# A change to a kernel

A Trainium2 kernel in raw Bass. Each change is traced through the code before it is run; then its result is given, and at the end why.

## The inputs

From the reference program:

~~~python
kernel_name = 'mk_early_fusion_d2_tok_img1024_r4_89ab06'
~~~

The reference program's inputs, by name, type and shape:

~~~text
x: float32 [8, 3, 256, 256]
txt: float32 [8, 128, 256]
L0_tok_scharr: float32 [2, 1, 3, 3]
L0_attn_W_Q: float32 [256, 256]
L0_attn_W_K: float32 [256, 256]
L0_attn_W_V: float32 [256, 256]
L0_attn_W_K_prime: float32 [256, 256]
L0_attn_W_O: float32 [256, 256]
L0_attn_alpha: float32 []
L0_ffn_w_gate: float32 [704, 256]
L0_ffn_w_up: float32 [704, 256]
L0_ffn_w_down: float32 [256, 704]
L1_attn_W_emb: float32 [2048, 256]
L1_attn_W_anchor: float32 [64, 64]
L1_attn_W_out: float32 [256, 1024]
L1_attn_b_out: float32 [256]
L1_ffn_w1s: float32 [256, 1024]
L1_ffn_w2s: float32 [256, 1024]
L1_ffn_w3s: float32 [1024, 256]
L1_ffn_W1: float32 [8, 256, 1024]
L1_ffn_W2: float32 [8, 256, 1024]
L1_ffn_W3: float32 [8, 1024, 256]
L1_ffn_Wg: float32 [256, 8]
~~~

## The kernel

This version passes the check below. Parts that the changes do not touch are left out, as marked.

~~~python
from contextlib import ExitStack
import concourse.bass as bass
from concourse import mybir
F32 = mybir.dt.float32
BF16 = mybir.dt.bfloat16
U32 = mybir.dt.uint32
I32 = mybir.dt.int32
ALU = mybir.AluOpType
ACT = mybir.ActivationFunctionType
AX = mybir.AxisListType
P = 128
B = 8
C = 256
KC = C // P
IMG = 256
TXT = 128
T = IMG + TXT
TT = T // P
# ... lines 19 to 21 left out
class Signal:
    def __init__(self, G, nc, name, per=0):
        self.sem = nc.alloc_semaphore(name=name)
        G["semaphores"].append(self.sem)
        self.per = per
    def at(self, i, n):
        return i * self.per + n
# ... lines 29 to 31 left out
def wait_all(eng, *waits):
    values = [eng.snap(eng.to_reg(signal.at(i, n))) for signal, i, n in waits]
    for (signal, _, _), value in zip(waits, values):
# ... lines 35 to 39 left out
class Steps:
    def __init__(self, eng, count, i):
        self.eng, self.count, self.i, self.n = eng, count, i, 0
    def did(self, instruction):
        instruction.then_inc(self.count.sem, 1)
        self.n += 1
    def settle(self):
        self.eng.wait_ge(self.count.sem, self.count.at(self.i, self.n))
    def end(self):
        assert self.n == self.count.per, (self.n, self.count.per)
def constants(nc, ctx, G):
    G["ident"] = ctx.enter_context(nc.sbuf_tensor("ident", [P, P], F32))
    G["eps"] = ctx.enter_context(nc.sbuf_tensor("eps", [P, 1], F32))
    G["h"] = ctx.enter_context(nc.sbuf_tensor("h", [P, NT, C], F32))
    G["mv"] = ctx.enter_context(nc.sbuf_tensor("mv", [P, NT, 2], F32))
    G["rstd"] = ctx.enter_context(nc.sbuf_tensor("rstd", [P, NT], F32))
    G["bn"] = ctx.enter_context(nc.sbuf_tensor("bn", [P, NT, 6], F32))
# ... lines 57 to 72 left out
H0, D0 = 16, C // 16
QUAD = 4
SLOT = 2 * D0
SLOTS = ((0, 0), (1, 0), (2, 0), (0, 1), (1, 1), (0, 2))
NS = len(SLOTS) * D0
KINDS = 2
# ... lines 79 to 99 left out
        at, n = self.room[buffer], 1
# ... lines 101 to 110 left out
def attention0(nc, block, G, E, x, txt, scharr, wq, wk, wv, wkp, wo, alpha, wgate, wup, wdown):
    h, mv, rstd, bn, ident, eps = G["h"], G["mv"], G["rstd"], G["bn"], G["ident"], G["eps"]
# ... lines 113 to 115 left out
    UNITS = H0 * KINDS
    GROUPS = UNITS // QUAD
    HALF = UNITS // 2
    NM = HALF * TT
    PARTS = (range(0, 2), range(2, TT))
    LAG = 3
    RING = [(u, t) for u in range(UNITS) for t in range(TT)]
    RING.insert(NM + LAG, (0, None))
    RING.append((1, None))
    NR = len(RING)
    def ring_part(v):
        last = UNITS - 1
        return range((NR - 1) * v // last, (NR - 1) * (v + 1) // last) if v < last else range(NR - 1, NR)
    BANK3 = {0: ("turn_outputs", 6), 3: ("values", 0), 4: ("turn_outputs", 7), 5: ("values", 1),
             6: ("turn_y", 0), 7: ("turn_y", 1), 8: ("turn_outputs", 0), 9: ("inputs", 0), 10: ("inputs", 1),
             11: ("project", 0), 12: ("turn_outputs", 1), 13: ("project", 1), 14: ("project", 2),
             15: ("project", 3), 16: ("turn_outputs", 2), 17: ("project", 4), 18: ("project", 5),
# ... lines 133 to 150 stand in the diff
        step, n = BANK3.get(v, (None, 0))
        of = {"turn_outputs": -1 if n >= GROUPS - 2 else 0, "values": 1, "turn_y": -1, "output": -1,
              "inputs": 2, "project": 2, None: None}[step]
        if step is None or not {-1: prev, 0: True, 1: more, 2: more2}[of]:
            return None, 0, 0
        return step, n, of
    with ExitStack() as ctx:
        def sb(name, shape, dt=F32):
            return ctx.enter_context(nc.sbuf_tensor(name, shape, dt))
# ... lines 160 to 162 left out
        al = sb("al", [P, KINDS])
# ... lines 164 to 168 left out
        qs = sb("qs", [P, 2, H0, T], BF16)
        ks = flat_buffer(E, "w12").bitcast(BF16).rearrange("p (b k h t) -> p b k h t", b=2, k=KINDS, h=H0)
        vp = sb("vp", [P, 2, TT, H0, SLOT])
        mx = sb("mx", [P, 2, 2 * NM])
        mx_of = mx[:, :, 0:NM].rearrange("p n (k h t) -> p n k h t", k=KINDS, t=TT)
        mneg = sb("mneg", [P, 2, 2, P], BF16)
# ... lines 175 to 180 left out
        kind_rows = sb("kind_rows", [4, KINDS, T], BF16)
        taps = sb("taps", [P, 2, 3, 3])
        ps = ctx.enter_context(nc.psum_tensor("ps_a0", [P, 8, 512], F32))
        pf = prob[:].rearrange("p a b c d -> p (a b c d)")
        room = [0]
        def in_prob(*shape):
            at, n = room[0], 1
            for s in shape:
                n *= s
            room[0] = at + n
            return pf[:, at:at + n]
# ... lines 192 to 206 stand in the diff
        def side_of(i):
            return place(side_rows, i, SW)
        wn = [w.rearrange("p (a c) -> p a c", a=KC) for w in
# ... lines 210 to 221 left out
        for n in range(2):
            for k in range(KC):
                for a in range(IT0):
                    moves.append(w4[:, n * NGU + a * C + k * P:n * NGU + a * C + (k + 1) * P])
        for a in range(IT0):
            for o in range(KC):
                moves.append(w4[:, 2 * NGU + o * PAD0 + a * P:2 * NGU + o * PAD0 + (a + 1) * P])
# ... lines 229 to 241 left out
        side_in = [sig(f"side_in{i}") for i in range(B)]
        side_zero, corner_in = sig("side_zero"), sig("corner_in")
        masks_done, ident_done, bands_done, borders = sig("masks_done"), sig("ident_done"), sig("bands_done"), sig("borders")
        gray_step, edges_done, mag_done, h_edge = sig("gray_step", 3), sig("edges_done", 1), sig("mag_done", 2), sig("h_edge", 1)
        stats_done, aggr_done, root_done, rstd_done = sig("stats_done", TT), sig("aggr_done", TT), sig("root_done"), sig("rstd_done")
        xn_done, xt_done, xT_done = sig("xn_done", TT), sig("xt_done", KC), sig("xT_done", KC)
        proj, hi_done, part_step = sig("proj", 3 * KC), sig("hi_done", 3 * KC), sig("part_step", 3 * KC)
        rest_done, ys_done = sig("rest_done", 3 * KC), sig("ys_done", GROUPS // 2)
# ... lines 250 to 252 left out
        stack_in = [[sig(f"stack_in{n}{m}", 16 * len(SLOTS)) for m in range(3)] for n in range(2)]
        ring_full, ring_free = sig("ring_full", NR), sig("ring_free", NR)
        mneg_step, mneg_done = sig("mneg_step", 2), sig("mneg_done", 2)
        mrow_in = [sig(f"mrow_in{n}", 64) for n in range(2)]
        st_done, exp_done = sig("st_done", 2 * UNITS), sig("exp_done", 2 * UNITS)
# ... lines 258 to 270 left out
        def _(sp):
# ... lines 272 to 276 left out
            def stacks(i, b, half):
                heads = slice(half * H0 // 2, (half + 1) * H0 // 2)
                for m in range(3):
                    sp.wait_ge(scr_out[m].sem, scr_out[m].at(i, 16))
                    for s, pair in enumerate(SLOTS):
                        k = pair[0] if m == 0 else pair[1]
                        to = qs[s * D0:(s + 1) * D0, b, heads] if m == 0 else ks[s * D0:(s + 1) * D0, b, m - 1, heads]
                        sp.dma_start(to, scratch[m, k].rearrange("(h d) t -> d h t", d=D0)[:, heads]
                                     ).then_inc(stack_in[half][m].sem, 16)
            def maxima(i, b, half):
                sp.wait_ge(mneg_done.sem, mneg_done.at(i, half + 1))
                for kp in range(KINDS):
                    for k in range(2):
                        r = NS + 2 * kp + k
                        n = NM // KINDS
                        sp.dma_start(qs[r:r + 1, b, half * H0 // 2:(half + 1) * H0 // 2]
                                     .rearrange("o h (a q) -> o (h a) q", q=P),
                                     mneg[kp * n:(kp + 1) * n, half, k]).then_inc(mrow_in[half].sem, 16)
# ... lines 295 to 302 left out
            def turn(i, b, prev, more, more2):
                if more:
                    if prev:
# ... lines 306 to 310 left out
                if more2:
                    wait_all(sp, *((stack_in[1][m], i + 2, 0) for m in range(3)))
                    store_parts(i + 2)
                    wait_all(sp, (st_done, i, 2 * HALF))
# ... lines 315 to 321 left out
                    sp.dma_start(pix[:, i % 2, ch], x[i, ch].rearrange("(a p) c -> p a c", p=P)
                                 ).then_inc(pix_in[i % 2].sem, 16)
            sp.dma_start(taps[:], scharr.rearrange("f o a b -> (f o a b)").partition_broadcast(P)
# ... lines 325 to 332 stand in the diff
                         txt.rearrange("b p c -> p b c")).then_inc(text_in.sem, 16)
            image(1)
            sp.dma_start(al[:, 0:1], alpha.rearrange("(a b) -> a b", b=1).partition_broadcast(P)
                         .rearrange("p a b -> p (a b)")).then_inc(alpha_in.sem, 16)
            def kinds(b):
                for kp in range(KINDS):
                    sp.dma_start(ks[NS:NS + 4, b, kp], kind_rows[:, kp].unsqueeze(1).to_broadcast([4, H0, T])
                                 ).then_inc(ks_ready[b].sem, 16)
            for i in range(2, B):
                image(i)
            sp.wait_ge(kinds_made.sem, 4)
            kinds(0)
# ... lines 345 to 351 stand in the diff
            store_parts(1)
            stacks(1, 1, 0)
            for half in range(2):
                maxima(0, 0, half)
            for_images(sp, turn)
        @block.gpsimd
        def _(pool):
            pool.memset(masks, 0.0).then_inc(masks_done.sem, 1)
            pool.memset(ident[:], 0.0).then_inc(masks_done.sem, 1)
# ... lines 361 to 364 left out
            pool.affine_select(ident[:], ident[:], [[-1, P]], ALU.not_equal, 1.0, base=0,
                               channel_multiplier=1).then_inc(ident_done.sem, 1)
            pool.wait_ge(bands_done.sem, 18)
            for kp in range(KINDS):
                pool.memset(kind_rows[:, kp], float(kp)).then_inc(kinds_made.sem, 1)
            pool.wait_ge(kinds_made.sem, 2)
            for kp in range(KINDS):
# ... lines 372 to 381 left out
        def _(pool):
            def low_parts(i, n):
                m, a = n // KC, n % KC
                pool.wait_ge(rest_done.sem, rest_done.at(i, n + 1))
                if a == 0 and (not isinstance(i, int) or i):
                    pool.wait_ge(scr_out[m].sem, scr_out[m].at(i, 0))
                pool.sem_inc(part_free.sem, 1)
# ... lines 389 to 392 left out
            def add_kinds(i, q):
                pool.wait_ge(y_done.sem, y_done.at(i, 2 * q + 2))
                to = y[:, :, q * QUAD * D0:(q + 1) * QUAD * D0].rearrange("p t (j d) -> p t j d", j=QUAD)
                pool.tensor_tensor(to, to, y2[:], ALU.add).then_inc(ys_done.sem, 1)
# ... lines 397 to 409 left out
            for t in range(FIRST_TILES):
# ... lines 411 to 414 left out
                pool.tensor_tensor(q, q, m, ALU.subtract).then_inc(first_rounded.sem, 1)
# ... lines 416 to 420 left out
        def _(pe):
# ... lines 422 to 434 left out
            def project_v(i, n, bank=3):
                for t in range(2 * n, min(2 * n + 2, TT)):
                    for k in range(KC):
                        mm = pe.matmul(ps[:, bank, t % 2 * C:(t % 2 + 1) * C], xT[:, k, t * P:(t + 1) * P],
                                       wT[:, WV, k], start=(k == 0), stop=(k == KC - 1))
                mm.then_inc(pv_done.sem, 1)
            def ring(i, b, entries):
                for r in entries:
                    u, t = RING[r]
                    if t == 0 and u % HALF == 0:
                        for m in range(3):
                            signal = stack_in[u // HALF][m]
                            pe.wait_ge(signal.sem, signal.at(i, 16 * len(SLOTS)))
                    back = 1 if r == NR - 1 else LAG
                    if r >= back:
                        pe.wait_ge(ring_free.sem, ring_free.at(i, r - back + 1))
                    elif not isinstance(i, int) or i:
                        pe.wait_ge(ring_free.sem, ring_free.at(i, 0))
                    if t is None:
                        mm = pe.transpose(ps[0:2 * NM, r % 3, 0:P], mx[:, u], ident[:])
                    else:
# ... lines 456 to 461 stand in the diff
                    signal = mrow_in[v // HALF]
                    pe.wait_ge(signal.sem, signal.at(i, signal.per))
                pe.wait_ge(exp_done.sem, exp_done.at(i, max(2 * v + part - (1 if more else 3), 0)))
                if v == 1 and not more:
                    pe.wait_ge(ring_free.sem, ring_free.at(i + 1, 0))
                for t in PARTS[part]:
                    mm = pe.matmul(ps[:, scores_at(v, more) + t, 0:T], ks[0:NS + 4, b, kp, hh, t * P:(t + 1) * P],
                                   qs[0:NS + 4, b, hh], start=True, stop=True)
                mm.then_inc(st_done.sem, 1)
            def values(i, b, g, t):
# ... lines 472 to 474 left out
                for j in range(QUAD):
                    mm = pe.matmul(ps[j * SLOT:(j + 1) * SLOT, 7, 0:T],
                                   vp[:, b, t, g // 2 * QUAD + j], prob[:, g % 2, j, t],
                                   start=(t == 0), stop=(t == TT - 1), tile_position=(0, j * SLOT))
# ... lines 479 to 500 left out
            def in_bank3(step, i, n, last):
                if last:
                    signal, image, count = last
                    pe.wait_ge(signal.sem, signal.at(image, count))
# ... lines 505 to 507 left out
            def turn(i, b, prev, more, more2):
                last = (y_done, i - 1, GROUPS - 2) if prev else (rest_done, 1, 3 * KC)
                for v in range(UNITS):
                    g, j = v // QUAD, v % QUAD
                    scores(i, b, v, 0, more)
                    if more:
                        ring(i + 1, 1 - b, ring_part(v)[:1])
                    scores(i, b, v, 1, more)
                    if more:
                        ring(i + 1, 1 - b, ring_part(v)[1:2])
                    if j and g:
                        values(i, b, g - 1, j - 1)
                    elif j and prev:
                        values(i - 1, 1 - b, GROUPS - 1, j - 1)
                    if more:
                        ring(i + 1, 1 - b, ring_part(v)[2:])
                    step, n, of = bank3(v, prev, more, more2)
# ... lines 525 to 546 stand in the diff
                    pe.wait_ge(wTe.sem, n - 3)
                for k in range(KC):
                    for a in range(KC):
# ... lines 550 to 563 stand in the diff
            for e, (step, n) in enumerate(PREPARE + [("values", 0), ("values", 1)]):
                if e >= 4:
                    signal, count = freed[e - 4]
                    pe.wait_ge(signal.sem, signal.at(0, count))
                do, signal = STEPS[step]
# ... lines 569 to 581 stand in the diff
                if i is not None:
                    edges(i, n)
            for b in range(2):
                pe.wait_ge(ks_ready[b].sem, 32)
            pe.wait_ge(vp_ready.sem, 2)
            pe.wait_ge(mag_done.sem, mag_done.at(B - 1, 2))
# ... lines 588 to 593 left out
            def turn_feed_forward_weights(first, end):
                for n in range(first, end):
# ... lines 596 to 599 left out
                    for q in range(4):
                        mm = pe.transpose(ps[:, TURN_BANKS[n % len(TURN_BANKS)], q * P:(q + 1) * P], moves[4 * n + q], ident[:])
# ... lines 602 to 619 left out
        def _(act):
            def copy_inputs(i, k, bank=3):
                act.wait_ge(xt_done.sem, xt_done.at(i, k + 1))
                act.copy(xT[:, k], ps[:, bank, 0:T]).then_inc(xT_done.sem, 1)
            def high_part(i, n, bank=3):
# ... lines 625 to 627 left out
                act.mul(parts[:, n // KC, 0, n % KC], ps[:, bank, 0:T],
                        float(D0) ** -0.5 if n < KC else 1.0).then_inc(hi_done.sem, 1)
            def copy_v(i, b, n, bank=3):
                act.wait_ge(pv_done.sem, pv_done.at(i, n + 1))
                t = min(2, TT - 2 * n)
                act.copy(vp[:, b, 2 * n:2 * n + t, :, 0:D0],
                         ps[:, bank, 0:t * C].rearrange("p (t h d) -> p t h d", t=t, h=H0)).then_inc(v_done.sem, 1)
# ... lines 635 to 639 left out
            def copy_y(i, k, bank=3):
                act.wait_ge(yt_done.sem, yt_done.at(i, k + 1))
                act.copy(yT[:, k], ps[:, bank, 0:T]).then_inc(yT_done.sem, 1)
            def turn(i, b, prev, more, more2):
                for v in range(UNITS):
                    g, j = v // QUAD, v % QUAD
                    for part, ts in enumerate(PARTS):
                        act.wait_ge(st_done.sem, st_done.at(i, 2 * v + part + 1))
                        if part == 0 and j == 0 and (prev or g >= 2):
                            act.wait_ge(av_done.sem, av_done.at(i, g - 1))
# ... lines 650 to 655 stand in the diff
                        copy_outputs(i - 1, GROUPS - 1)
                    step, n, of = bank3(v, prev, more, more2)
                    if step == "inputs":
                        copy_inputs(i + of, n)
# ... lines 660 to 664 left out
                        copy_y(i + of, n)
            def magnitudes(i):
                u = i % 2
                act.wait_ge(edges_done.sem, edges_done.at(i, 1))
# ... lines 669 to 675 stand in the diff
                tiles = slice(first * TT, end * TT)
                act.activation(rstd[:, tiles], mv[:, tiles, 1], ACT.Sqrt, bias=eps[:]).then_inc(root_done.sem, 1)
            def sides(i):
                gray, side = gray_of(i), side_of(i)
                act.wait_ge(gray_step.sem, gray_step.at(i, 3))
# ... lines 681 to 687 stand in the diff
            magnitudes(0)
            for n in range(5):
                act.wait_ge(wTd.sem, n + 1)
                act.copy(wT[:, n].rearrange("p k c -> p (k c)"), ps[:, n % 4]).then_inc(wTe.sem, 1)
            roots(0, 1)
# ... lines 693 to 697 left out
            roots(1, 2)
# ... lines 699 to 701 left out
                    sides(n + 2)
            for n in range(2):
                copy_v(0, 0, n, (4 * KC + n) % 4)
# ... lines 705 to 710 stand in the diff
                    if step == "inputs":
                        copy_inputs(1, n)
                    else:
                        high_part(1, n)
# ... lines 715 to 722 stand in the diff
                act.wait_ge(hm_done.sem, hm_done.at(end, 0))
                tiles = slice(first * TT, end * TT)
                act.activation(rstd[:, tiles], mv[:, tiles, 1], ACT.Sqrt, bias=eps[:]).then_inc(root_done.sem, 1)
# ... lines 726 to 746 left out
        def _(dve):
            def inputs(i):
                if not isinstance(i, int) or i:
                    dve.wait_ge(xt_done.sem, xt_done.at(i, 0))
                for t in range(TT):
                    n = i * TT + t
                    dve.tensor_scalar(xn[:, t], h[:, n], mv[:, n, 0:1], rstd[:, bass.ds(n, 1)],
                                      ALU.subtract, ALU.mult).then_inc(xn_done.sem, 1)
            def low_parts(i, n, bank=3):
# ... lines 756 to 760 left out
                dve.scalar_tensor_tensor(rest[:, a], ps[:, bank, 0:T], scale, parts[:, m, 0, a],
                                         ALU.mult, ALU.subtract).then_inc(rest_done.sem, 1)
            def ring(i, entries):
                for r in entries:
                    u, t = RING[r]
                    dve.wait_ge(ring_full.sem, ring_full.at(i, r + 1))
                    if t is not None:
                        hh = u // 2
                        at = mx_of[:, hh // (H0 // 2), u % 2, hh % (H0 // 2), t:t + 1]
                        dve.tensor_reduce(at, ps[:, r % 3, 0:T], AX.X, ALU.max).then_inc(ring_free.sem, 1)
                    else:
                        dve.tensor_scalar(mneg[0:NM, u, 0], ps[0:NM, r % 3, 0:P], -1.0, None, ALU.mult
                                          ).then_inc(mneg_step.sem, 1)
                        dve.wait_ge(mneg_step.sem, mneg_step.at(i, u + 1))
                        dve.scalar_tensor_tensor(mneg[0:NM, u, 1], ps[0:NM, r % 3, 0:P], -1.0, mneg[0:NM, u, 0],
# ... lines 776 to 781 stand in the diff
                to = y[:, :, q * QUAD * D0:(q + 1) * QUAD * D0].rearrange("p t (j d) -> p t j d", j=QUAD)
                dve.wait_ge(oT_done.sem, oT_done.at(i, g + 1))
                if g == 0 and (not isinstance(i, int) or i):
# ... lines 785 to 790 left out
                dve.scalar_tensor_tensor(y2[:] if kp else to, o[:, :, :, 0:D0], al[:, kp:kp + 1],
                                         rec[:].unsqueeze(3).to_broadcast([P, TT, QUAD, D0]), ALU.mult, ALU.mult
                                         ).then_inc(y_done.sem, 1)
            def add(i, n, bank=3):
# ... lines 795 to 797 left out
                dve.tensor_tensor(at, at, ps[:, bank, 0:t * C].rearrange("p (t c) -> p t c", t=t), ALU.add
# ... lines 799 to 817 left out
            def fp4_step(n, k):
# ... lines 819 to 836 left out
                elif k == 6:
                    done = dve.scalar_tensor_tensor(q, q, SHRINK, m, ALU.mult, ALU.add)
                elif k == 7:
                    done = dve.tensor_tensor(q, q, m, ALU.subtract)
                else:
                    done = dve.tensor_tensor(src, q, w4sc.unsqueeze(2).to_broadcast([P, NB4, BLOCK]), ALU.mult)
                done.then_inc(w4_step.sem, 1)
            def turn(i, b, prev, more, more2):
# ... lines 845 to 848 left out
                for v in range(UNITS):
                    if more:
                        ring(i + 1, ring_part(v))
                    step, n, of = bank3(v, prev, more, more2)
                    if step == "turn_outputs":
                        normalize(i + of, n)
                    elif step == "project":
                        low_parts(i + of, n)
                    elif step == "output":
# ... lines 858 to 863 stand in the diff
                        gather_moments(B - 2, B - 1)
                    if not more:
                        for s in fp4_part(v):
                            fp4_step(*divmod(s, w4_step.per))
            def make_gray(i):
                u = i % 2
                g = gray_of(i)[:, :, 1:IMG + 1]
                dve.wait_ge(pix_in[u].sem, pix_in[u].at(i // 2, 48))
                dve.tensor_scalar(g, pix[:, u, 0], GRAY[0], None, ALU.mult).then_inc(gray_step.sem, 1)
                for ch in (1, 2):
                    dve.wait_ge(gray_step.sem, gray_step.at(i, ch))
                    dve.scalar_tensor_tensor(g, pix[:, u, ch], GRAY[ch], g, ALU.mult, ALU.add).then_inc(gray_step.sem, 1)
            def edge_rows(i):
                dve.wait_ge(mag_done.sem, mag_done.at(i, 2))
                dve.tensor_tensor(h[:, i * TT:i * TT + 2], mag[:, i % 2, 0], mag[:, i % 2, 1], ALU.add).then_inc(h_edge.sem, 1)
            def moments(i):
                dve.wait_ge(h_edge.sem, h_edge.at(i, 1))
                for t in range(i * TT, (i + 1) * TT):
                    dve.bn_stats(bn[:, t], h[:, t]).then_inc(stats_done.sem, 1)
                for t in range(i * TT, (i + 1) * TT):
                    dve.wait_ge(stats_done.sem, t + 1)
                    dve.bn_aggr(mv[:, t], bn[:, t]).then_inc(aggr_done.sem, 1)
            def inverses(n, first, end):
                dve.wait_ge(root_done.sem, n + 1)
                tiles = slice(first * TT, end * TT)
                dve.reciprocal(rstd[:, tiles], rstd[:, tiles]).then_inc(rstd_done.sem, 1)
                dve.wait_ge(rstd_done.sem, n + 1)
            dve.memset(eps[:], EPS).then_inc(borders.sem, 1)
            dve.memset(corner, 0.0).then_inc(side_zero.sem, 1)
            dve.memset(side_rows[0][0][:, 0:2 * SW], 0.0).then_inc(side_zero.sem, 1)
# ... lines 894 to 896 left out
            dve.memset(mx[:], 0.0).then_inc(borders.sem, 1)
# ... lines 898 to 900 left out
            for f in range(2):
                for kx in range(3):
# ... lines 903 to 905 left out
                    dve.tensor_scalar(main, masks[:, 0], tap(0), None, ALU.mult).then_inc(bands_done.sem, 1)
                    n += 1
                    for ky in (1, 2):
                        dve.wait_ge(bands_done.sem, n)
                        dve.scalar_tensor_tensor(main, masks[:, ky], tap(ky), main, ALU.mult, ALU.add
                                                 ).then_inc(bands_done.sem, 1)
# ... lines 912 to 916 left out
            dve.memset(side_rows[0][0][:, 2 * SW:], 0.0).then_inc(side_zero.sem, 1)
            dve.memset(side_rows[1][0], 0.0).then_inc(side_zero.sem, 1)
            make_gray(2)
            dve.wait_ge(alpha_in.sem, 16)
            dve.tensor_scalar(al[:, 1:2], al[:, 0:1], -1.0, 1.0, ALU.mult, ALU.add).then_inc(bands_done.sem, 1)
            edge_rows(0)
            dve.wait_ge(text_in.sem, 16)
            moments(0)
            inverses(0, 0, 1)
# ... lines 926 to 928 left out
            moments(1)
# ... lines 930 to 933 left out
                    make_gray(5 + n // 2)
            inverses(1, 1, 2)
            inputs(1)
# ... lines 937 to 968 stand in the diff
                dve.scalar_tensor_tensor(xb, h[:, t], mv[:, t, 0:1], rstd[:, t:t + 1].to_broadcast([P, C]),
                                         ALU.subtract, ALU.mult).then_inc(first_step.sem, 1)
                dve.wait_ge(first_step.sem, first_step.at(t, 1))
                dve.tensor_reduce(s[:, 0], blocks(xb), AX.X, ALU.max, apply_absolute_value=True).then_inc(first_step.sem, 1)
                dve.wait_ge(first_step.sem, first_step.at(t, 2))
                dve.scalar_tensor_tensor(s[:, 1], s[:, 0], 1.0 / 6.0, F.tiny[:, 0:C // BLOCK], ALU.mult, ALU.max
# ... lines 975 to 978 left out
                dve.scalar_tensor_tensor(blocks(xb), blocks(xb), SHRINK,
                                         s[:, 2].unsqueeze(2).to_broadcast([P, C // BLOCK, BLOCK]),
                                         ALU.mult, ALU.mult).then_inc(first_step.sem, 1)
# ... lines 982 to 997 left out
def middle(nc, block, G, wemb, wanc, wout, bout, E, w1s, w2s, w3s, W1, W2, W3, done0, ended):
    h, mv, rstd, ident, bn = G["h"], G["mv"], G["rstd"], G["ident"], G["bn"]
    with ExitStack() as ctx:
        def sb(name, shape, dt=F32):
            return ctx.enter_context(nc.sbuf_tensor(name, shape, dt))
        def sig(name, per=0):
            return Signal(G, nc, name, per)
        ps = ctx.enter_context(nc.psum_tensor("ps_m", [P, 8, 512], F32))
# ... lines 1006 to 1051 left out
        lg_done, gmax_done, sub_done, exp_done = sig("lg_done", TT), sig("gmax_done", TT), sig("sub_done", TT), sig("exp_a1", TT)
# ... lines 1053 to 1075 left out
        def half(n):
# ... lines 1077 to 1086 left out
        def _(sp):
# ... lines 1088 to 1104 left out
        def _(dve):
# ... lines 1106 to 1126 left out
            def hidden(i, t, first):
                for s in range(2):
# ... lines 1129 to 1132 left out
                    dve.tensor_tensor(hid[:, t % 2, s * HALF0:(s + 1) * HALF0], gate[:, u % 2], ps[:, 2 * (u % 2) + 1, 0:HALF0],
                                      ALU.mult).then_inc(hid_done.sem, 1)
# ... lines 1135 to 1153 left out
            def inverses(n, first, end):
                dve.wait_ge(root1_done.sem, n + 2)
                dve.reciprocal(rstd[:, first:end], rstd[:, first:end]).then_inc(rstd1_done.sem, 1)
                dve.wait_ge(rstd1_done.sem, n + 2)
            def anchors():
# ... lines 1159 to 1161 left out
                for a in range(2):
                    for n in range(2):
                        dve.tensor_copy(bd[half(n), a, half(swapped(a, n))], ps[half(n), 7, 0:A1]).then_inc(bd_done.sem, 1)
# ... lines 1165 to 1178 left out
            dve.sem_inc(x_step.sem, 4 * 2)
            dve.sem_inc(xd_done.sem, 2)
# ... lines 1181 to 1186 left out
            def inputs1(i, b):
                for t in range(TT):
                    n = i * TT + t
                    dve.tensor_scalar(xn[:, b, t], h[:, n], mv[:, n, 0:1], rstd[:, bass.ds(n, 1)],
                                      ALU.subtract, ALU.mult).then_inc(xn_done.sem, 1)
            def less_max(i, t, bank=0):
                x = psf[:, bank * 512:bank * 512 + ANCH].rearrange("p (h a) -> p h a", a=A1)
                dve.wait_ge(lg_done.sem, lg_done.at(i, t + 1))
                dve.tensor_reduce(gmax[:, t % 2], x, AX.X, ALU.max).then_inc(gmax_done.sem, 1)
# ... lines 1196 to 1206 left out
            def expert_inputs():
# ... lines 1208 to 1213 left out
                for t in range(TT):
                    dve.tensor_scalar(E["x0"][:, t], h[:, t], mv[:, t, 0:1], rstd[:, t:t + 1],
                                      ALU.subtract, ALU.mult).then_inc(entry_xn.sem, 1)
            def turn1(i, b, more):
# ... lines 1218 to 1235 left out
                dve.scalar_tensor_tensor(cs[:, 3], cs[:, 0], TINY, cs[:, 2], ALU.is_ge, ALU.mult).then_inc(cs_done.sem, 1)
# ... lines 1237 to 1274 left out
        def _(pool):
            def inputs(i, t):
# ... lines 1277 to 1280 left out
                pool.tensor_tensor(q, q, m, ALU.subtract).then_inc(xp_step.sem, 1)
# ... lines 1282 to 1284 left out
            def hidden(i, t, first):
# ... lines 1286 to 1289 left out
                pool.tensor_tensor(q, q, m, ALU.subtract).then_inc(hp_step.sem, 1)
# ... lines 1291 to 1301 left out
            pool.sem_inc(xp_step.sem, 2 * 2)
            pool.sem_inc(xq_done.sem, 2)
# ... lines 1304 to 1332 left out
            pool.sem_inc(freed.sem, 1)
        @block.tensor
        def _(pe):
# ... lines 1336 to 1393 left out
            pe.sem_inc(xt_done.sem, 1)
# ... lines 1395 to 1424 left out
            def turn1(i, b, more):
# ... lines 1426 to 1443 left out
                for a in range(PAIRS):
                    for k in range(KC):
                        for n in range(2):
                            of = a * P + swapped(a, n) * A1
                            mm = pe.matmul(ps[half(n), 2, a * A1:(a + 1) * A1], wvT[:, k, a * P + n * D1:a * P + (n + 1) * D1],
                                           yT[:, k, of:of + A1], start=(k == 0), stop=(k == KC - 1),
                                           tile_position=(0, n * D1))
# ... lines 1451 to 1456 left out
                pe.sem_inc(g_ready.sem, 1)
                for a in range(PAIRS):
                    for n in range(2):
                        m = swapped(a, n)
                        mm = pe.matmul(g_bank(a)[half(m)], oT[half(n), a], woT[half(n), a], start=True, stop=True,
                                       tile_position=(n * D1, m * D1))
# ... lines 1463 to 1499 left out
        def _(act):
# ... lines 1501 to 1540 left out
            act.sem_inc(xm_step.sem, 2)
            act.sem_inc(xm_done.sem, 2)
            act.sem_inc(xT_done.sem, 1)
            wait_for(act, done0, "moments")
            act.activation(rstd[:, NT - TT:], mv[:, NT - TT:, 1], ACT.Sqrt, bias=G["eps"][:]).then_inc(root1_done.sem, 1)
            for_images(act, turn)
            def roots(first, end):
                act.wait_ge(new_aggr.sem, end)
                act.activation(rstd[:, first:end], mv[:, first:end, 1], ACT.Sqrt, bias=G["eps"][:]).then_inc(root1_done.sem, 1)
            def copy_weights(first, last):
                for n in range(first, last):
                    to = (wvT[:].rearrange("p k c -> p (k c)"), woT[:].rearrange("p a c -> p (a c)"))[n // 4]
                    act.wait_ge(turned1.sem, n + 1)
                    act.copy(to[:, n % 4 * 512:(n % 4 + 1) * 512], ps[:, TURN_BANKS[n % 4]]).then_inc(copied1.sem, 1)
# ... lines 1555 to 1617 left out
def expert_buffers(nc, ctx):
    entry = ctx.enter_context(nc.sbuf_tensor("entry", [P, TT * C + KC * T], F32))
    return {"w12": ctx.enter_context(nc.sbuf_tensor("w12", [P, 3, 2, KC, INTER1], F32)),
            "w3": ctx.enter_context(nc.sbuf_tensor("w3", [P, 3, IT1, C], F32)),
# ... lines 1622 to 1624 left out
            "empty": ctx.enter_context(nc.sbuf_tensor("empty_row", [P, C + 1], F32)),
            "xs": nc.dram_tensor("grouped_x", [(SLOTS1 + 2) * P, C], F32, kind="Internal").ap(),
            "hs": nc.dram_tensor("grouped_h", [(SLOTS1 + 1) * P, C + 1], F32, kind="Internal").ap()}
def experts(nc, block, G, E, W1, W2, W3, Wg, out, done1):
    h, mv, rstd, ident = G["h"], G["mv"], G["rstd"], G["ident"]
    w12, w3, xs_dram, hs_dram = E["w12"], E["w3"], E["xs"], E["hs"]
    rows = out.rearrange("b t c -> (b t) c")
    def buffer(e):
        return (e + 1) % 3
    def enter(eng):
        wait_for(eng, done1, "freed")
        eng.sem_inc(done1["entered"][0].sem, 1)
    with ExitStack() as ctx:
        def sb(name, shape, dt=F32):
            return ctx.enter_context(nc.sbuf_tensor(name, shape, dt))
        def sig(name, per=0):
            return Signal(G, nc, "e_" + name, per)
        ps = ctx.enter_context(nc.psum_tensor("ps_e", [P, 8, 512], F32))
# ... lines 1643 to 1672 left out
        wg_in, root_done, rstd_done = sig("wg_in"), sig("root_e"), sig("rstd_e")
# ... lines 1674 to 1695 left out
        def _(sp):
# ... lines 1697 to 1713 left out
            sp.sem_inc(all_out.sem, 1)
            sp.wait_ge(all_out.sem, 1)
        @block.gpsimd
        def _(pool):
# ... lines 1718 to 1754 left out
            with pool.Fori(0, total) as s:
                pool.wait_ge(id_done.sem, id_done.at(s, 1))
                pool.sem_inc(y_seen.sem, 1)
# ... lines 1758 to 1761 left out
        def _(pe):
# ... lines 1763 to 1787 left out
            pe.sem_inc(xt_done.sem, 1)
# ... lines 1789 to 1822 left out
            def turn_slot(count):
                pe.wait_ge(x_in.sem, count)
# ... lines 1825 to 1855 left out
        def _(act):
# ... lines 1857 to 1869 left out
            wait_for(act, done1, "moments")
            act.activation(rstd[:, NT - TT:], mv[:, NT - TT:, 1], ACT.Sqrt, bias=G["eps"][:]).then_inc(root_done.sem, 1)
            act.sem_inc(xT_done.sem, 1)
# ... lines 1873 to 1896 left out
        def _(dve):
            def inputs(i):
                for t in range(TT):
                    n = i * TT + t
                    dve.tensor_scalar(xall[:, n], h[:, n], mv[:, n, 0:1], rstd[:, n:n + 1],
                                      ALU.subtract, ALU.mult).then_inc(xn_done.sem, 1)
# ... lines 1903 to 1942 left out
            def count():
                dve.wait_ge(rank_done.sem, 1)
                step.did(dve.tensor_scalar(tiles[:], ps[:, 7, NT * E8:NT * E8 + E8], 1.0 / P, 127.0 / 256.0, ALU.mult, ALU.add))
                step.settle()
                step.did(dve.tensor_scalar(tiles[:], tiles[:], ROUND, ROUND, ALU.add, ALU.subtract))
                step.settle()
                step.did(dve.tensor_scalar(tiles[:], tiles[:], 1.0, None, ALU.max))
                step.settle()
# ... lines 1951 to 1964 left out
            dve.sem_inc(xn_done.sem, TT)
            inputs(1)
            dve.wait_ge(root_done.sem, 1)
            dve.reciprocal(rstd[:, NT - TT:], rstd[:, NT - TT:]).then_inc(rstd_done.sem, 1)
            dve.wait_ge(rstd_done.sem, 1)
# ... lines 1970 to 1986 left out
            def turned(count):
                dve.wait_ge(rt_done.sem, count)
# ... lines 1989 to 1991 left out
            with dve.Fori(0, total) as s:
                dve.wait_ge(o_done.sem, o_done.at(s, 0))
                for n in range(HALVES):
# ... lines 1995 to 1997 left out
                    dve.tensor_tensor(hid_r[:, n * 4:(n + 1) * 4].rearrange("p a t -> p (a t)"), gel_r[:, n], ps[:, 2 * n + 1],
                                      ALU.mult).then_inc(rhid_done.sem, 1)
# ... lines 2000 to 2004 left out
def early_fusion(nc, x, txt, scharr, wq, wk, wv, wkp, wo, alpha, wgate, wup, wdown, wemb, wanc, wout, bout,
                 w1s, w2s, w3s, W1, W2, W3, Wg, out):
    with ExitStack() as ctx:
        G = {"semaphores": []}
        constants(nc, ctx, G)
        E = expert_buffers(nc, ctx)
# ... lines 2011 to 2023 left out
def kernel(**inputs):
# ... lines 2025 to 2030 left out
    for name in _INS:
# ... lines 2032 to 2035 left out
        args.append(nc.dram_tensor(f"in_{name}_dram", a.shape, _mybir.dt.from_np(a.dtype), kind="ExternalInput").ap())
    for i, (shape, dtype) in enumerate(_OUTS):
        dt = _mybir.dt.from_np(_np.dtype(dtype))
        args.append(nc.dram_tensor(f"out_{i}_dram", shape, dt, kind="ExternalOutput").ap())
# ... lines 2040 to 2043 left out
~~~

## The check

Each version is built for the chip and then run in the instruction-level simulator with its race detector on. The run must end, and the outputs must be finite and agree with the reference within bounds. A version can fail by a data race, a semaphore race, a deadlock, NaN or inf, wrong values, a read of memory that it has not written, or a refusal by the build. The simulator fills memory that was never written with NaN and refuses most reads of bytes that still belong to an earlier tile.

## Change 1, to the kernel above

~~~diff
--- before.py
+++ after.py
@@ -133,18 +133,29 @@
              19: ("output", 0), 20: ("turn_outputs", 3), 21: ("output", 1), 24: ("turn_outputs", 4),
              28: ("turn_outputs", 5)}
     PREPARE = [("inputs", n) for n in range(KC)] + [("project", n) for n in range(3 * KC)]
-    EARLY = 3
-    FIRST = -(-NR // EARLY)
-    TAPS = [(f, kx) for f in range(2) for kx in range(4)]
-    BESIDE = 6
-    def first_ring(r):
-        return range(r * EARLY, min((r + 1) * EARLY, NR))
+    FIRST_RING = [(2 * hh + k, False) for half in range(2) for k in range(KINDS)
+                  for hh in range(half * H0 // 2, (half + 1) * H0 // 2)]
+    FIRST_RING.insert(HALF + 2, (0, True))
+    FIRST_RING.append((1, True))
+    FIRST = len(FIRST_RING)
+    FIRST_BANKS = (0, 4)
+    PIECES = 7
+    CORNERS = PIECES - 1
+    UPPER = 64
+    BESIDE, HELD = 5, 6
+    LATER = 22
+    def first_bank(s):
+        return FIRST_BANKS[s % 2 if s < FIRST - 1 else 0]
+    def first_done(s):
+        return sum(1 if turned else TT for _, turned in FIRST_RING[:s])
     def edge_piece(r):
-        j, n = divmod(r - len(PREPARE), len(TAPS))
-        return (j + BESIDE, n) if 0 <= j < B - BESIDE else (None, None)
+        j, n = divmod(r - len(PREPARE), PIECES + 1)
+        return (j + BESIDE, n) if 0 <= j < B - BESIDE and n < PIECES else (None, None)
     def edges_before(r, back):
         i, n = edge_piece(r - back)
-        return i if n == len(TAPS) - 1 else None
+        return i if n == CORNERS else None
+    def edge_bank(i, f):
+        return 4 + 2 * (i % 2) + f if i < BESIDE else (3, 7)[f]
     def scores_at(v, more):
         return 4 if more or v % 2 == 0 else 0
     def bank3(v, prev, more, more2):
@@ -192,15 +203,15 @@
         pix = in_prob(2, 3, 2, IMG).rearrange("p (u c a n) -> p u c a n", u=2, c=3, a=2)
         mag = in_prob(2, 2, 2, IMG).rearrange("p (u f a n) -> p u f a n", u=2, f=2, a=2)
         band = in_prob(2, 3, P).rearrange("p (f k n) -> p f k n", f=2, k=3)
-        corner = in_prob(2, P)[0:6].rearrange("p (f n) -> p f n", f=2)
+        corner = in_prob(P)[0:UPPER + 6]
         masks = in_prob(len(OFFS), P).rearrange("p (o n) -> p o n", o=len(OFFS))
         k1 = ks[:, 1].rearrange("p k h t -> p (k h t)").bitcast(F32)
         q1 = qs[:, 1].rearrange("p h t -> p (h t)").bitcast(F32)
         GW, SW = 2 * (IMG + 2), 2 * IMG
-        grays = [(k1[:, 0:BESIDE * GW], 0), (in_prob(B - BESIDE, GW), BESIDE)]
-        side_rows = [(q1[0:6, 0:BESIDE * SW], 0), (in_prob(B - BESIDE, SW)[0:6], BESIDE)]
+        grays = [(k1[:, 0:HELD * GW], 0), (in_prob(B - HELD, GW), HELD)]
+        side_rows = [(q1[0:UPPER + 6, 0:HELD * SW], 0), (in_prob(B - HELD, SW)[0:UPPER + 6], HELD)]
         def place(areas, i, width):
-            area, first = areas[i >= BESIDE]
+            area, first = areas[i >= HELD]
             return area[:, (i - first) * width:(i - first + 1) * width].rearrange("p (a n) -> p a n", a=2)
         def gray_of(i):
             return place(grays, i, GW)
@@ -325,8 +336,10 @@
                          .rearrange("p (f a b) -> p f a b", f=2, a=3)).then_inc(taps_in.sem, 16)
             image(0)
             sp.wait_ge(side_zero.sem, 2)
-            sp.dma_start(corner[0:3, :, P - 1], scharr[:, 0, 2, :].rearrange("f b -> b f"), allow_slow_non_contiguous=True).then_inc(corner_in.sem, 16)
-            sp.dma_start(corner[3:6, :, 0], scharr[:, 0, 0, :].rearrange("f b -> b f"), allow_slow_non_contiguous=True).then_inc(corner_in.sem, 16)
+            for f in range(2):
+                for to, at, ky in ((f * UPPER, P - 1, 2), (f * UPPER + 3, 0, 0)):
+                    sp.dma_start(corner[to:to + 3, at:at + 1], scharr[f, :, ky, :].rearrange("o b -> b o"),
+                                 allow_slow_non_contiguous=True).then_inc(corner_in.sem, 16)
             for n, w in enumerate((wq, wk, wkp, wv, wo)):
                 sp.dma_start(wn[n], w.rearrange("(a p) c -> p a c", p=P)).then_inc(w_in.sem, 16)
             sp.dma_start(h[:].rearrange("p (b t) c -> p b t c", t=TT)[:, :, 2, :],
@@ -345,7 +358,7 @@
             store_parts(0)
             stacks(0, 0, 0)
             stacks(0, 0, 1)
-            sp.wait_ge(edges_done.sem, edges_done.at(BESIDE, 0))
+            sp.wait_ge(edges_done.sem, edges_done.at(HELD, 0))
             kinds(1)
             for m in range(3):
                 sp.wait_ge(stack_in[1][m].sem, stack_in[1][m].at(1, 0))
@@ -456,6 +469,24 @@
                         mm = pe.matmul(ps[:, r % 3, 0:T], qs[0:NS, b, u // 2, t * P:(t + 1) * P],
                                        ks[0:NS, b, u % 2, u // 2], start=True, stop=True)
                     mm.then_inc(ring_full.sem, 1)
+            def first_ring(s):
+                u, turned = FIRST_RING[s]
+                at = first_bank(s)
+                if not turned:
+                    half, n = divmod(FIRST_RING[:s].count((u, turned)) + s - (s > HALF + 2), HALF)
+                    for m in {0: (0, 1), HALF // 2: (2,)}.get(n, ()):
+                        pe.wait_ge(stack_in[half][m].sem, stack_in[half][m].at(0, 16 * len(SLOTS)))
+                if s == 1:
+                    pe.wait_ge(mag_done.sem, mag_done.at(BESIDE, 0))
+                if s >= 2:
+                    pe.wait_ge(ring_free.sem, ring_free.at(0, first_done(s if s == FIRST - 1 else s - 1)))
+                if turned:
+                    pe.transpose(ps[0:2 * NM, at, 0:P], mx[:, u], ident[:]).then_inc(ring_full.sem, 1)
+                else:
+                    for t in range(TT):
+                        mm = pe.matmul(ps[:, at + t, 0:T], qs[0:NS, 0, u // 2, t * P:(t + 1) * P],
+                                       ks[0:NS, 0, u % 2, u // 2], start=True, stop=True)
+                    mm.then_inc(ring_full.sem, TT)
             def scores(i, b, v, part, more):
                 hh, kp = v // (2 * QUAD) * QUAD + v % QUAD, v // QUAD % 2
                 if v % HALF == 0 and part == 0:
@@ -525,22 +556,24 @@
                     if step:
                         last = in_bank3(step, i + of, n, last)
             def edges(i, n):
-                u, (f, kx) = i % 2, TAPS[n]
                 gray, side = gray_of(i), side_of(i)
+                out = [ps[:, edge_bank(i, f)].rearrange("p (a c) -> p a c", a=2) for f in range(2)]
                 if n == 0:
                     pe.wait_ge(gray_step.sem, gray_step.at(i, 3))
                     if i >= 2:
-                        pe.wait_ge(mag_done.sem, mag_done.at(i - 1, 0))
-                if i == 0 and kx == 0:
-                    pe.wait_ge(bands_done.sem, 9 * (f + 1))
-                out = ps[:, 4 + 2 * u + f].rearrange("p (a c) -> p a c", a=2)
-                if kx < 3:
-                    mm = pe.matmul(out, band[:, f, kx], gray[:, :, kx:kx + IMG], start=(kx == 0), stop=False)
+                        pe.wait_ge(mag_done.sem, mag_done.at(i - 1 if i < BESIDE else i, 0))
+                    if i == BESIDE:
+                        pe.wait_ge(rest_done.sem, rest_done.at(1, 3 * KC))
+                if n < CORNERS:
+                    f, kx = divmod(n, 3)
+                    if i == 0 and kx == 0:
+                        pe.wait_ge(bands_done.sem, 9 * (f + 1))
+                    pe.matmul(out[f], band[:, f, kx], gray[:, :, kx:kx + IMG], start=(kx == 0), stop=False)
                 else:
-                    if f == 0:
-                        pe.wait_ge(side_in[i].sem, 32)
-                    mm = pe.matmul(out, corner[:, f], side, start=False, stop=True)
-                if n == len(TAPS) - 1:
+                    pe.wait_ge(side_in[i].sem, 64)
+                    for f in range(2):
+                        rows = slice(f * UPPER, f * UPPER + 6)
+                        mm = pe.matmul(out[f], corner[rows], side[rows], start=False, stop=True, tile_position=(f * UPPER, 0))
                     mm.then_inc(edges_done.sem, 1)
             def turn_weight(n):
                 if n >= 4:
@@ -550,14 +583,14 @@
                         mm = pe.transpose(ps[:, n % 4, k * C + a * P:k * C + (a + 1) * P],
                                           wn[n][:, a, k * P:(k + 1) * P], ident[:])
                 mm.then_inc(wTd.sem, 1)
-            pe.wait_ge(corner_in.sem, 32)
-            for n in range(len(TAPS)):
+            pe.wait_ge(corner_in.sem, 64)
+            for n in range(PIECES):
                 edges(0, n)
             pe.wait_ge(ident_done.sem, 1)
             pe.wait_ge(w_in.sem, 80)
             for n in range(5):
                 turn_weight(n)
-            for n in range(len(TAPS)):
+            for n in range(PIECES):
                 edges(1, n)
             pe.wait_ge(wTe.sem, 5)
             freed = []
@@ -569,13 +602,13 @@
                 do(0, n, e % 4)
                 freed.append((signal, n + 1))
             for i in range(2, BESIDE):
-                for n in range(len(TAPS)):
+                for n in range(PIECES):
                     edges(i, n)
             pe.wait_ge(rest_done.sem, rest_done.at(0, 3 * KC))
             pe.wait_ge(v_done.sem, v_done.at(0, 2))
             last = None
             for r in range(FIRST):
-                ring(0, 0, first_ring(r))
+                first_ring(r)
                 if r < len(PREPARE):
                     last = in_bank3(PREPARE[r][0], 1, PREPARE[r][1], last)
                 i, n = edge_piece(r)
@@ -650,6 +683,8 @@
                         at = scores_at(v, more)
                         act.activation(prob[:, g % 2, j, ts.start:ts.stop], ps[:, at + ts.start:at + ts.stop, 0:T], ACT.Exp
                                        ).then_inc(exp_done.sem, 1)
+                    if not prev and v == LATER + B - 2:
+                        roots(3, B)
                     if j == QUAD - 1 and g:
                         copy_outputs(i, g - 1)
                     if v == QUAD - 1 and prev:
@@ -669,7 +704,7 @@
                 if i >= 2:
                     act.wait_ge(h_edge.sem, h_edge.at(i - 1, 0))
                 for f in range(2):
-                    act.activation(mag[:, u, f].rearrange("p a c -> p (a c)"), ps[:, 4 + 2 * u + f], ACT.Abs,
+                    act.activation(mag[:, u, f].rearrange("p a c -> p (a c)"), ps[:, edge_bank(i, f)], ACT.Abs,
                                    scale=0.5).then_inc(mag_done.sem, 1)
             def roots(first, end):
                 act.wait_ge(aggr_done.sem, aggr_done.at(end, 0))
@@ -681,7 +716,9 @@
                 act.wait_ge(side_zero.sem, 2 if i < 2 else 4)
                 for a, row in ((1, gray[0:1, 1, 0:IMG]), (0, gray[P - 1:P, 0, 0:IMG])):
                     shifted = bass.AP(row.tensor, row.offset, [list(row.ap[0]), [1, 3], [1, IMG]])
-                    act.dma_start(side[3 * (1 - a):3 * (2 - a), 1 - a], shifted).then_inc(side_in[i].sem, 16)
+                    for f in range(2):
+                        to = f * UPPER + 3 * (1 - a)
+                        act.dma_start(side[to:to + 3, 1 - a], shifted).then_inc(side_in[i].sem, 16)
             act.wait_ge(borders.sem, 3)
             sides(0)
             sides(1)
@@ -705,6 +742,8 @@
             sides(7)
             for i in range(2, BESIDE):
                 magnitudes(i)
+                if i == 3:
+                    roots(2, 3)
             for r in range(FIRST):
                 if r < len(PREPARE):
                     step, n = PREPARE[r]
@@ -715,8 +754,6 @@
                 i = edges_before(r, 0)
                 if i is not None:
                     magnitudes(i)
-                if edges_before(r, 4) == B - 1:
-                    roots(2, B)
             act.wait_ge(h_edge.sem, h_edge.at(B, 0))
             for_images(act, turn)
             def feed_forward_roots(first, end):
@@ -776,6 +813,21 @@
                                                  ALU.mult, ALU.subtract).then_inc(mneg_done.sem, 1)
                         dve.wait_ge(mneg_done.sem, mneg_done.at(i, u + 1))
                         dve.sem_inc(ring_free.sem, 1)
+            def first_ring(s):
+                u, turned = FIRST_RING[s]
+                bank = first_bank(s)
+                dve.wait_ge(ring_full.sem, ring_full.at(0, first_done(s + 1)))
+                if not turned:
+                    hh = u // 2
+                    at = mx_of[:, hh // (H0 // 2), u % 2, hh % (H0 // 2)]
+                    dve.tensor_reduce(at, ps[:, bank:bank + TT, 0:T], AX.X, ALU.max).then_inc(ring_free.sem, TT)
+                else:
+                    dve.tensor_scalar(mneg[0:NM, u, 0], ps[0:NM, bank, 0:P], -1.0, None, ALU.mult).then_inc(mneg_step.sem, 1)
+                    dve.wait_ge(mneg_step.sem, mneg_step.at(0, u + 1))
+                    dve.scalar_tensor_tensor(mneg[0:NM, u, 1], ps[0:NM, bank, 0:P], -1.0, mneg[0:NM, u, 0],
+                                             ALU.mult, ALU.subtract).then_inc(mneg_done.sem, 1)
+                    dve.wait_ge(mneg_done.sem, mneg_done.at(0, u + 1))
+                    dve.sem_inc(ring_free.sem, 1)
             def normalize(i, g):
                 q, kp = g // 2, g % 2
                 o = ps[:, 3, 0:T].rearrange("p (t j e) -> p t j e", t=TT, j=QUAD)
@@ -858,6 +910,10 @@
                         add(i + of, n)
                         if n == 1:
                             new_moments(i + of)
+                    if not prev and LATER <= v < LATER + B - 3:
+                        moments(v - LATER + 3)
+                    if not prev and v == LATER + B:
+                        inverses(3, 3, B)
                     if more and not more2 and 24 <= v < 30:
                         gather_moments(v - 24, v - 23)
                     if v == UNITS - 8 and not more:
@@ -937,32 +993,31 @@
             make_gray(7)
             for i in range(2, BESIDE - 1):
                 edge_rows(i)
-                moments(i)
+                if i == 2:
+                    moments(i)
             dve.wait_ge(borders.sem, 4)
             dve.wait_ge(bands_done.sem, 19)
-            for r in range(FIRST + 1):
-                ring(0, first_ring(r))
+            for r in range(FIRST):
+                first_ring(r)
                 if r < len(PREPARE) and PREPARE[r][0] == "project":
                     low_parts(1, PREPARE[r][1])
                 if r == 2:
                     edge_rows(BESIDE - 1)
                 if r == 3:
-                    moments(BESIDE - 1)
+                    inverses(2, 2, 3)
                 i = edges_before(r, 2)
                 if i is not None:
                     edge_rows(i)
-                    moments(i)
-            inverses(2, 2, B)
             for_images(dve, turn)
             normalize(B - 1, GROUPS - 2)
             normalize(B - 1, GROUPS - 1)
             dve.memset(F.hz[:, :, INTER0:], 0.0).then_inc(w4_zero.sem, 1)
             dve.memset(F.tiny, 1e-12).then_inc(w4_zero.sem, 1)
             dve.memset(F.floor, FLOOR).then_inc(w4_zero.sem, 1)
-            dve.wait_ge(root_done.sem, 4)
+            dve.wait_ge(root_done.sem, 5)
             tiles = slice(0, (B - 1) * TT)
             dve.reciprocal(rstd[:, tiles], rstd[:, tiles]).then_inc(rstd_done.sem, 1)
-            dve.wait_ge(rstd_done.sem, 4)
+            dve.wait_ge(rstd_done.sem, 5)
             dve.wait_ge(w4_zero.sem, 6)
             def quantize_first(t):
                 s, xb = F.xs[:, t], F.xb[:, t]
~~~

### Trace

1. Hunks in order.
- Constants: FIRST_RING replaces EARLY; PIECES=7, HELD=6, LATER=22; edge_bank gives banks 3 and 7 from image 5 on.
- Buffers: corner becomes 70 rows; grays and side_rows hold six images in k1 and q1, two in prob.
- SP: four corner DMAs; kinds(1) waits for edges_done.at(HELD, 0).
- PE: first_ring with ring_full += 3; edges split in 7 pieces, corner matmuls at row tiles 0 and 64; waits of 64.
- ACT: edge_bank, doubled side DMAs, roots(2,3) after magnitudes(3), roots(3,B) in the first turn.
- DVE: first_ring with a three-bank reduce; moments(3..7) and inverses(3,3,B) moved to the first turn; final root_done and rstd_done counts 5.

2. Constants: UNITS=32, HALF=16, NM=48, NR=98. FIRST_RING has 32 pairs plus two turns, so FIRST=34. The insert at 18 puts (0,True) after half 0 (s=0..15) and s=16,17; (1,True) is s=33. first_done(34)=32*3+2=98=NR, so image 1 starts at the base that `ring_free.at(i, 0)` expects.

3. Does PE wait for the right stacks? With `s - (s > HALF + 2)`, s=0 gives (0,0) and m 0,1; s=8 gives (0,8) and m=2, exactly when u turns odd and ks kind 1 is read; s=16 gives (1,0); s=25 gives (1,8), the first odd u of half 1. The count() term is 0 since entries are unique. All correct.

4. Banks 0-2 and 4-6 alternate. s=2 waits for first_done(1)=3, which is s=0's reduce. s=18 (bank 0) waits for first_done(17)=51, so all 16 half-0 maxima are in mx before the transpose. s=20 waits for first_done(19)=55, which includes the turn's `sem_inc`. s=33 goes to bank 0 straight after s=32 in bank 0, but waits for first_done(33), everything. That same wait frees banks 4-6 for scores(0).

5. First use: s=0 needs banks 0-2 free of preparation; the waits rest_done.at(0,6) and v_done.at(0,2) stand before the loop. s=1 takes 4-6, formerly edges 0..4: `mag_done.at(BESIDE, 0)`=10 covers all five images.

6. Edge banks 3 and 7. edge_piece gives image 5 at r=8..14, image 6 at 16..22, image 7 at 24..30; r=32,33 give None. Bank 3 belongs to PREPARE until r=7; edges(5,0) waits for rest_done.at(1,6), and for mag_done.at(5,0) for bank 7. Images 6 and 7 wait for mag_done.at(i,0), the previous reads. After the loop `pe.wait_ge(mag_done.sem, mag_done.at(B - 1, 2))` guards bank 3 for values(1,0) and bank 7.

7. Does the new rest_done wait close a cycle? DVE does low_parts(1,5) at r=7 after first_ring(7), which needs only PE r=7. SP has issued stacks for image 0, both halves, before it waits for edges_done 6, met at PE r=14. Image 1's parts need image 0's store, already issued, not store_parts(1). Maxima come later in SP and are needed only by scores. No cycle shows.

8. Space. k1 has 2*16*384 bf16 = 6144 fp32; six grays take 3096. q1 has 6144 bf16 = 3072 fp32; six side areas take 6*512 = 3072, an exact fit. In prob the corner falls by 128. Whether an unseen buffer occupies k1 between 2580 and 3096 is in lines left out.

9. Image 5's gray and side lie under image 1's stacks. Images 6 and 7 in prob are covered by ACT's wait h_edge.at(B,0) before the first exp.

10. Corner operands. Four DMAs of [3,1], 16 each, meet the wait of 64; rows 0..2 column 127 take ky=2 and rows 3..5 column 0 take ky=0, for both f, as before. Memsets of `corner` and side_rows cover all 70 rows. Side a=1 goes to rows 0..2 slot 0, a=0 to rows 3..5 slot 1, also at +64. Both matmul operands start at partition 64 for f=1, matching tile_position (64,0).

11. Do two row tiles meet in one bank? Corner f=0 and f=1 write different banks. The band matmul before uses all 128 rows, so it is not a separate row tile beside them. The Trainium skill's TensorE page states that matmuls complete in program order, so edges_done on the f=1 matmul covers f=0 too. The stops come after every start in each bank, and no other group starts in banks 3 or 7 meanwhile.

12. DVE reduce: input [128,3,384] in PSUM, output mx_of[...] [128,3], one PSUM input; legal. One completion adds 3. The Trainium skill's quick reference lists compute increments of 1; whether the builder refuses 3 on a matmul is not printed. The encoded amount is a plain argument, and waits only use cumulative totals.

13. Edge rows. ACT takes 5,6,7 at r=14,22,30; DVE adds at r=16,24,32, all below 34. mag is double buffered: magnitudes(5) waits for h_edge.at(4,0), edge_rows(3), done before the loop. ACT's roots(2,3) waits for moments(2), which DVE issues before edge_rows(3); magnitudes(3) waits only for edge_rows(0..1). No cycle.

14. Moments: v=22..26 gives images 3..7 in order, so `stats_done >= t+1` stays cumulative. ACT roots(3,B) at v=28 waits for aggr_done 24, DVE inverses at v=30 for root_done 4. ACT at 28 depends on DVE 26, DVE 30 on ACT 28: forward only. h of images 3..7 is unchanged in the first turn, since "output" has of=-1 and prev is false.

15. Image 2's inputs in the first turn use rstd from inverses(2,2,3) at r=3, waited by rstd_done 3. Image 3 is read a turn later, after v=30. Root counts: 1,2,3,4, then feed-forward 5, matching the changed final waits.

16. mneg and mx reuse: image 1 writes mx[:,0] only after ring_full passes 98, past both transposes. Image 1's first mneg write follows r=51 in v=16, after PE waited mrow_in[1].

17. Weighing: no fault follows from printed lines. The riskiest access is image 5's gray and side under image 1's stacks, closed by `edges_done.at(HELD, 0)`. Left over are the increment of 3 and hidden uses of k1. The forecast is a pass.

Verdict before the run: it passes the check (chance of passing: 80 in 100).

### Result

The version passed the check. It also gave the right result on a Trainium2 chip.

## Why change 1 passed

A near version failed with a data race:

~~~text
PsumBankConflict: PSUM bank conflict (core 0): DVE READ(ps_a0) and the earlier PE WRITE(ps_a0) both use PSUM bank 4, partitions 0-31, and nothing orders them: the earlier instruction is PE instruction #225 and engine DVE is only synchronized with PE instructions through #224.
Prior Instruction I-1278 :  PE Matmult wait:S[exp_done]>=0 out=[dt.float32@ps_a0_set+2048:[[4096, 128], [1, 384]]] in=[dt.bfloat16@qs_set:[[12288, 100], [1, 384]], dt.bfloat16@w12_set:[[24576, 100], [1, 128]]] start_tensor_calc=True stop_tensor_calc=True tile_size=(128, 128) tile_position=(0, 0) 
[cut]
~~~

From that version to this one:

~~~diff
--- before.py
+++ after.py
@@ -145,4 +145,6 @@
     BESIDE, HELD = 5, 6
     LATER = 22
+    def first_bank(s):
+        return FIRST_BANKS[s % 2 if s < FIRST - 1 else 0]
     def first_done(s):
         return sum(1 if turned else TT for _, turned in FIRST_RING[:s])
@@ -470,5 +472,5 @@
             def first_ring(s):
                 u, turned = FIRST_RING[s]
-                at = FIRST_BANKS[s % 2]
+                at = first_bank(s)
                 if not turned:
                     half, n = divmod(FIRST_RING[:s].count((u, turned)) + s - (s > HALF + 2), HALF)
@@ -814,5 +816,5 @@
             def first_ring(s):
                 u, turned = FIRST_RING[s]
-                bank = FIRST_BANKS[s % 2]
+                bank = first_bank(s)
                 dve.wait_ge(ring_full.sem, ring_full.at(0, first_done(s + 1)))
                 if not turned:
~~~

The easiest place to break is the last turned entry, s=33. It is odd, so the near version's `FIRST_BANKS[s % 2]` put it in bank 4. DVE reads that bank twice for `mneg`.

In the printed lines PE then waits only for `ks_ready`, `vp_ready` and the last `mag_done`, none of which follows the reads at s=33. The `scores` for v=0, part 0, then write banks 4 and 5. Their waits are `mrow_in[0]`, which follows from the s=18 turn, and `exp_done` at `max(2 * v + part - 1, 0)` = 0. Neither covers the reads at s=33.

The message fits: a Matmult with `wait:S[exp_done]>=0`, output at `ps_a0_set+2048` (4*512, bank 4), 100 input rows (NS+4), against a DVE READ. The message does not name the read, but the repair changes the bank of s=33 alone, and the version with it passed.

`first_bank` now returns `FIRST_BANKS[0]` for s=33. First scores with `more` stay in banks 4 to 6, and bank 0 is next written by image 1's ring, behind `ring_free.at(i, 0)` = 98, which counts the final `dve.sem_inc(ring_free.sem, 1)`. Before s=33, PE waits for `first_done(33)` = 97, which frees bank 0 from s=32 and banks 4 to 6 from s=31.

The rule is the Trainium skill's PSUM page: two engines must not use one bank and quadrant at once. The checker's message reports the same conflict.

The trace in hindsight. The forecast was right. Step 4 decided it: it put s=33 in bank 0, behind 97 of 98 ring counts, and saw that this wait frees banks 4 to 6 for the scores. Step 2 supplied the other half, image 1 starting at 98. Neither said why bank 4 would have failed, and step 17 named another access as the riskiest.

Step 8 left the k1 range to unprinted lines, step 12 left the increment of 3 open, and step 15 leans on a partly hidden DVE turn. The passing check and the correct chip result settle these doubts for this kernel.

To carry over. When a change lets a preparation loop share PSUM banks with the phase after it, check the last entry separately: which bank it takes, who writes that bank next, and whether that writer waits for the last reader.
